# A change to a kernel

A Trainium2 kernel in raw Bass. Each change is traced through the code before it is run; then its result is given, and at the end why.

## The inputs

The reference program's inputs, by name, type and shape:

~~~text
x: float32 [4, 1024, 256]
ctx_2048: float32 [4, 64, 512]
L0_attn_w_qkva: float32 [256, 768]
L0_attn_gamma: float32 [256]
L0_xattn_Wq: float32 [256, 1024]
L0_xattn_Wkv: float32 [512, 2048]
L0_xattn_null_kv: float32 [2, 64]
L0_xattn_Wout: float32 [1024, 256]
L0_xattn_ln_scale: float32 [256]
L0_xattn_ln_bias: float32 [256]
L0_ffn_w_gate: float32 [1024, 256]
L0_ffn_w_up: float32 [1024, 256]
L0_ffn_w_down: float32 [256, 1024]
~~~

## The kernel

This version passes the check below. Parts that the changes do not touch are left out, as marked.

~~~python
from contextlib import ExitStack
import concourse.bass as bass
from concourse import mybir
F32 = mybir.dt.float32
F32R = mybir.dt.float32r
BF16 = mybir.dt.bfloat16
I16 = mybir.dt.int16
ALU = mybir.AluOpType
ACT = mybir.ActivationFunctionType
AX = mybir.AxisListType
P = 128
MAGIC = 12582912.0
QMAX = 127.0
CLIP = 1e-5
def decoder_layer(nc, x, ctx_in, w_qkva, gamma, Wq, Wkv, null_kv, Wout, ln_scale, ln_bias,
                  w_gate, w_up, w_down, out):
    B, N, D = x.shape
    MK, CTX = ctx_in.shape[1:]
    INNER = Wq.shape[1]
    DH = null_kv.shape[1]
    H = INNER // DH
    FI = w_gate.shape[0]
    T = B * N // P
    TB = N // P
    KD = D // P
# ... lines 26 to 28 left out
    HC = INNER // P
    J = MK + 1
    HB = H // 2
    CC = CTX // P
    FC = FI // P
    BM = B * MK
    assert (KD, GT, DH, MK, H, N // GN) == (2, 4, 64, 64, 16, 2) and BM == 256 and HB * MK == 512
    x_t = x.rearrange("b n d -> (b n) d").rearrange("(t p) d -> p t d", p=P)
    out_t = out.rearrange("b n d -> (b n) d").rearrange("(t p) d -> p t d", p=P)
    with ExitStack() as stack:
        def sbuf(name, shape, dt=F32):
            return stack.enter_context(nc.sbuf_tensor(name, shape, dt))
        def sem(name):
            return stack.enter_context(nc.semaphore(name))
        psum = stack.enter_context(nc.psum_tensor("psum", [P, 8, 512], F32))
        def bank(b, n=512):
            return psum[:, b, 0:n]
        def banks(b, n):
# ... lines 47 to 53 stand in the diff
        wuT = sbuf("wuT", [P, KD, FI], BF16)
        wdT = sbuf("wdT", [P, FC, D], BF16)
        ident = sbuf("ident", [P, P])
# ... lines 57 to 63 stand in the diff
        lb_bc = sbuf("lb_bc", [P, D])
        gcol = sbuf("gcol", [P, KD])
        st1 = sbuf("st1", [P, GT, 6])
        mv1 = sbuf("mv1", [P, GT, 2])
        pw_in = sbuf("pw_in", [P, 2 * GT])
        pw_out = sbuf("pw_out", [P, 2 * GT])
        nrm = sbuf("nrm", [P, 3, GT])
        r1 = sbuf("r1", [P, 2, GT])
        nmr1 = sbuf("nmr1", [P, 2, GT])
        st2 = sbuf("st2", [P, GT, 6])
        mv2 = sbuf("mv2", [P, GT, 2])
        ve2 = sbuf("ve2", [P, GT])
        nulls = sbuf("nulls", [P, 2])
# ... lines 77 to 83 stand in the diff
        st3 = sbuf("st3", [P, 6])
        mv3 = sbuf("mv3", [P, 2, 2])
        sc3 = sbuf("sc3", [P, 2, 3])
        st4 = sbuf("st4", [P, 2, 6])
        mv4 = sbuf("mv4", [P, 2, 2])
        sc4 = sbuf("sc4", [P, 2, 3])
# ... lines 90 to 97 stand in the diff
            w1hi = early.enter_context(nc.sbuf_tensor("w1hi", [P, KD, 3 * D], F32R))
            w1lo = early.enter_context(nc.sbuf_tensor("w1lo", [P, KD, 3 * D], F32R))
            xT1hi = early.enter_context(nc.sbuf_tensor("xT1hi", [P, 2, KD, GN], F32R))
            xT1lo = early.enter_context(nc.sbuf_tensor("xT1lo", [P, 2, KD, GN], F32R))
            region_b = early.enter_context(nc.sbuf_tensor("region_b", [P, 2048 + 9216], F32))
        Mhi = sbuf("Mhi", [P, KD, B, H * MK], F32R)
        Mlo = sbuf("Mlo", [P, KD, B, H * MK], F32R)
        region_c = sbuf("region_c", [P, 4096])
# ... lines 106 to 120 left out
        c = carve(region_c, [("sg", FI), ("h", FI), ("n", 2 * D // 2),
                             ("nq", FI // 2), ("nhT", FI // 2), ("wsum", D)])
        wsum = c["wsum"]
        hid3 = [c["sg"], c["h"]]
# ... lines 125 to 143 left out
        WN = FI * D // P
        raw = [region_w[:, i * WN:(i + 1) * WN] for i in range(3)]
# ... lines 146 to 148 left out
        s = carve(region_d, [("y", 2 * D), ("z", 2 * D), ("nT", 2 * D // 2), ("nh", FI // 2), ("free", D),
                             ("xn", 4 * D), ("e", 2 * H * J), ("p", 2 * H * MK), ("pT", HC * P),
                             ("nhT", FI // 2)])
        xn2 = s["xn"].rearrange("p (r d) -> p r d", r=4)
        e2 = s["e"].rearrange("p (r n) -> p r n", r=2)
# ... lines 154 to 157 left out
        nT3 = s["nT"].bitcast(BF16).rearrange("p (r k n) -> p r k n", r=2, k=KD)
        nh3 = s["nh"].bitcast(BF16)
        nh_end = s["xn"][:, 0:FI // 2].bitcast(BF16)
# ... lines 161 to 222 left out
        vnull_ready = sem("vnull_ready")
        absum_done = sem("absum_done")
        tot_psum = sem("tot_psum")
        wscale_done = sem("wscale_done")
# ... lines 227 to 234 left out
        sim_psum = sem("sim_psum")
        max_done = sem("max_done")
        shift_done = sem("shift_done")
        sim_sub = sem("sim_sub")
        exp_done = sem("exp_done")
# ... lines 240 to 244 left out
        pT0_ready = sem("pT0_ready")
        pT1_ready = sem("pT1_ready")
# ... lines 247 to 267 left out
        hw_done = sem("hw_done")
# ... lines 269 to 272 left out
        zw_done = sem("zw_done")
# ... lines 274 to 277 left out
        up_psum = sem("up_psum")
        silu_ready = sem("silu_ready")
        h_ready = sem("h_ready")
# ... lines 281 to 287 left out
        def positive(value):
            return not isinstance(value, int) or value > 0
        def registers(eng, *values):
            return [value if isinstance(value, int) else eng.to_reg(value) for value in values]
        def exists(n, count):
            return not isinstance(n, int) or 0 <= n < count
        def upto(n, count):
# ... lines 295 to 300 stand in the diff
            return n >> 1
        def batch(n):
            b = n >> (TB.bit_length() - 1)
            return b if isinstance(b, int) else b.with_bounds(min_val=0, max_val=B - 1)
        def groups(step):
            for g in range(-2, NG + 2):
                step(g, g % 2)
# ... lines 308 to 312 left out
        def _(sp):
            def load_by_columns(i, w):
                for k in range(w.shape[1] // P):
                    at = k * w.shape[0]
                    sp.dma_start(raw[i][:, at:at + w.shape[0]].rearrange("p (o c) -> p o c", c=P),
# ... lines 318 to 321 left out
            sp.dma_start(xs[:, GT * 0:GT * 1, :], x_t[:, GT * 0:GT * 1, :]).then_inc(x_loaded[0], 16)
# ... lines 323 to 327 left out
            sp.dma_start(xs[:, GT * 1:GT * 2, :], x_t[:, GT * 1:GT * 2, :]).then_inc(x_loaded[1], 16)
            sp.dma_start(xs[:, GT * 2:GT * 3, :], x_t[:, GT * 2:GT * 3, :]).then_inc(x_loaded[2], 16)
            load_by_columns(0, w_gate)
            load_by_columns(1, w_up)
            sp.dma_start(xs[:, GT * 3:, :], x_t[:, GT * 3:, :]).then_inc(x_loaded[3], 16)
# ... lines 333 to 339 left out
            for i in range(2):
                sp.dma_start(nulls[0:DH, i:i + 1], null_kv[i].rearrange("(d o) -> d o", o=1)) \
                    .then_inc(null_loaded, 16)
                sp.dma_start(nulls[DH:P, i:i + 1], null_kv[i].rearrange("(d o) -> d o", o=1)) \
# ... lines 344 to 348 left out
            sp.dma_start(ls_bc[:, :], ln_scale.rearrange("(o d) -> o d", o=1).broadcast_to([P, D])) \
                .then_inc(ln_loaded, 16)
            sp.dma_start(lb_bc[:, :], ln_bias.rearrange("(o d) -> o d", o=1).broadcast_to([P, D])) \
                .then_inc(ln_loaded, 16)
            weight_T(0, wgT)
            weight_T(1, wuT)
# ... lines 355 to 360 left out
            def transpose_z(t):
                sp.wait_ge(n3_ready, t + 1)
                if t > 1:
                    sp.wait_ge(up_psum, t - 1)
                sp.dma_start_transpose(nT3[:, t % 2, :, :], n3[:, t % 2, :]).then_inc(nT_ready[t % 2], 16)
            def store(t):
                sp.wait_ge(x3_done, t + 1)
                sp.dma_start(out_t[:, t, :], xs[:, t, :]).then_inc(stored, 16)
# ... lines 369 to 396 left out
        def _(pool):
# ... lines 398 to 401 left out
            pool.wait_ge(ident_set, 2)
            for t in (ident, ident16):
                pool.affine_select(out=t[:, :], in_=t[:, :], compare_op=ALU.not_equal, fill=1.0, base=0,
                                   pattern=[[-1, P]], channel_multiplier=1).then_inc(ident_set, 1)
            pool.memset(ones[:, :], 1.0).then_inc(consts_set, 1)
            pool.memset(ones_r[:, :].bitcast(F32), 1.0).then_inc(consts_set, 1)
            pool.memset(nvsel[:, :], 0.0).then_inc(nvsel_zero, 1)
# ... lines 409 to 415 stand in the diff
            def stage1(g, u):
                if exists(g + 2, NG):
                    pool.wait_ge(pw_in_set, 2 * (g + 2) + 2)
                    pool.tensor_tensor(pw_out[:, :], pw_in[:, :], expo[:, :], ALU.pow).then_inc(pw_done, 1)
                if exists(g - 2, NG):
                    pool.wait_ge(ve2_done, g - 1)
                    pool.tensor_tensor(rstd2[:, (g - 2) * GT:(g - 1) * GT], ve2[:, :], expo[:, 0:GT], ALU.pow) \
                        .then_inc(rstd2_done, 1)
                if exists(g - 1, COPIED):
                    pool.wait_ge(yT_copied, g)
                    rows = xs[:, (g - 1) * GT:g * GT, :]
                    pool.tensor_tensor(rows, rows, yTs, ALU.add).then_inc(x1_done, 1)
                if isinstance(g, int) and g == NG - 2:
                    pool.wait_ge(null_loaded, 64)
                    pool.tensor_scalar(nulls_neg[:, :], nulls[:, :], -1.0, 0.0, ALU.mult, ALU.add) \
                        .then_inc(nulls_negated, 1)
                    rounded(0)
                    rounded(1)
                if isinstance(g, int) and g == NG - 1:
# ... lines 435 to 441 stand in the diff
            pool.tensor_tensor(wsum, wout[:, 0, :], wout[:, 1, :], ALU.add).then_inc(wout_summed, 1)
            for pair in range(2, HC):
                pool.wait_ge(wout_summed, pair - 1)
                pool.tensor_tensor(wsum, wsum, wout[:, pair, :], ALU.add).then_inc(wout_summed, 1)
            pool.wait_ge(ln_loaded, 32)
            def add_output(t):
                v = t % 2
                pool.wait_ge(y2_ready, t + 1)
                pool.tensor_tensor(y2[:, v, :], y2[:, v, :], ls_bc[:, :], ALU.mult).then_inc(y2_scaled, 1)
                pool.wait_ge(y2_scaled, t + 1)
                pool.tensor_tensor(y2[:, v, :], y2[:, v, :], lb_bc[:, :], ALU.add).then_inc(y2_biased, 1)
                pool.wait_ge(y2_biased, t + 1)
                pool.tensor_tensor(xs[:, t, :], xs[:, t, :], y2[:, v, :], ALU.add).then_inc(x2_done, 1)
            def probabilities(t):
# ... lines 456 to 459 left out
                e = e2[:, v, :].rearrange("p (h j) -> p h j", j=J)
                pool.tensor_tensor(p2[:, v, :].rearrange("p (h j) -> p h j", j=MK), e[:, :, 0:MK],
                                   rden[:, v, :].unsqueeze(2).broadcast_to([P, H, MK]), ALU.mult) \
# ... lines 463 to 472 left out
            def deviation4(t):
# ... lines 474 to 477 left out
                pool.tensor_scalar(sc4[:, u, 0:1], mv4[:, u, 1:2], 1e-5, None, ALU.add).then_inc(ve4_done, 1)
# ... lines 479 to 481 left out
                pool.tensor_scalar(sc4[:, u, 2:3], mv4[:, u, 0:1], sc4[:, u, 1:2], -1.0, ALU.mult, ALU.mult) \
                    .then_inc(nmr4_done, 1)
            def deviation3(t):
                u = t % 2
                pool.wait_ge(mv3_done, t + 1)
                pool.tensor_scalar(sc3[:, u, 0:1], mv3[:, u, 1:2], 1e-6, None, ALU.add).then_inc(ve3_done, 1)
# ... lines 488 to 490 left out
                pool.tensor_scalar(sc3[:, u, 2:3], mv3[:, u, 0:1], sc3[:, u, 1:2], -1.0, ALU.mult, ALU.mult) \
                    .then_inc(nmr3_done, 1)
            def quantise_z(t):
                v = t % 2
                pool.wait_ge(qr_done, t + 1)
                pool.tensor_scalar(z3[:, v, :], z3[:, v, :], qr[:, v, 1:2], MAGIC, ALU.mult, ALU.add) \
# ... lines 497 to 500 left out
                pool.tensor_scalar(n3[:, v, :], z3[:, v, :], 1.0, -MAGIC, ALU.mult, ALU.add).then_inc(n3_ready, 1)
# ... lines 502 to 531 left out
        def _(act):
            act.preload_act_table(ACT.Sigmoid)
            def absum_of(i):
                act.wait_ge(ffn_loaded[i], FFN_LOADS[i])
                act.activation(tern[i], raw[i], ACT.Abs, accum_out=absum[:, i:i + 1]).then_inc(absum_done, 1)
            def stage1(g, u):
                v = 1 - u
                if exists(g - 1, COPIED):
                    act.wait_ge(yT_psum, g)
                    if positive(g - 1):
                        act.wait_ge(x1_done, g - 1)
                    act.activation(yTs, banks(6, 2).rearrange("p b (t d) -> p (b t) d", d=D), ACT.Copy) \
                        .then_inc(yT_copied, 1)
                if exists(g, NG):
                    act.wait_ge(a_psum, g + 1)
                    if positive(2 * g):
                        act.wait_ge(hid_done, 2 * g)
                    if positive(g - 1):
                        act.wait_ge(y1_done, g - 1)
                    act.activation(hid[:, u, :, :], banks(2, 2), ACT.Sigmoid).then_inc(sig_ready, 1)
                if exists(g + 1, NG):
                    act.wait_ge(xT1_psum, g + 2)
                    if positive(g):
                        act.wait_ge(q_psum, g)
                    act.activation(xT1hi[:, v, :, :], banks(0, 2), ACT.Copy).then_inc(xT1_hi, 1)
                if exists(g + 2, NG):
                    act.wait_ge(nmr1_done, g + 3)
                    if positive(g + 1):
                        act.wait_ge(xT1_psum, g + 1)
                    for t in range(GT):
                        act.activation(xn1[u][:, t, :], xs[:, (g + 2) * GT + t, :], ACT.Identity,
                                       bias=nmr1[:, u, t:t + 1], scale=r1[:, u, t:t + 1]).then_inc(xn1_done, 1)
                if g in (1, 2, 3):
                    absum_of(g - 1)
                if isinstance(g, int) and g == NG - 1:
                    act.wait_ge(ctxT_psum, 1)
                    act.activation(ctxT.rearrange("p k n -> p (k n)"), banks(0, 2).rearrange("p b n -> p (b n)"),
# ... lines 569 to 571 left out
            for k in range(KD):
                act.activation(w1hi[:, k, :], w1[:, k, :], ACT.Copy, scale=gcol[:, k:k + 1]).then_inc(w1_hi, 1)
            groups(stage1)
            act.preload_act_table(ACT.Exp)
            act.wait_ge(wqT_psum, 1)
            act.activation(wqT[:, 0:HC // 2, :].rearrange("p c n -> p (c n)"),
                           banks(2, 2).rearrange("p b n -> p (b n)"), ACT.Copy, scale=DH ** -0.5) \
# ... lines 579 to 581 left out
            def put_kvT(i):
                act.wait_ge(fT_psum, i + 1)
                if positive(i - 3):
                    act.wait_ge(fold_psum, i - 3 if i - 4 < HC else HC + (i - 4 - HC) // 2 + 1)
                null = 0 if i < HC else 1
                act.activation(kvT[:, i % 4, :], bank(i % 2, BM), ACT.Identity, bias=nulls_neg[:, null:null + 1]) \
                    .then_inc(kvT_ready, 1)
            def put_keys_hi(i):
                act.wait_ge(fold_psum, i + 1)
                for half_ in range(2):
                    at = slot_of(2 * i + half_) * MK
                    act.activation(Mhi[:, :, :, at:at + MK],
                                   bank(2 + 2 * (i % 2) + half_).rearrange("p (k b j) -> p k b j", k=KD, b=B),
                                   ACT.Copy).then_inc(m_hi, 1)
            def put_values_second(q):
# ... lines 597 to 599 left out
                for half_ in range(2):
                    act.activation(VW[:, 2:4, 2 * q + half_, :], bank(3 + 2 * half_).rearrange("p (b n) -> p b n", b=2),
                                   ACT.Copy).then_inc(vw_second, 1)
            def norm2(n, slot):
                act.activation(xn2[:, slot, :], xs[:, n, :], ACT.Identity, bias=nmr2[:, bass.ds(n, 1)],
                               scale=rstd2[:, bass.ds(n, 1)]).then_inc(xn2_ready, 1)
            def norm2_pair(q, r):
                if positive(q - 1):
# ... lines 608 to 610 left out
            def xT2_pair(q, r):
                act.wait_ge(xT2_psum, q + 1)
                if positive(4 * q - 4):
                    act.wait_ge(sim_psum, 4 * q - 4)
                act.activation(xT2hi[:, r, :, :], bank(6).rearrange("p (k n) -> p k n", k=KD), ACT.Copy) \
                    .then_inc(xT2_ready, 1)
            def norm_out(n, v):
                act.wait_ge(nmr3_done, n)
                if positive(n - 2):
                    act.wait_ge(x2_done, n - 2)
                act.activation(y2[:, v, :], bank(7, D), ACT.Identity, bias=sc3[:, v, 2:3],
                               scale=sc3[:, v, 1:2]).then_inc(y2_ready, 1)
            def silu_gate(n, v):
                if n < T - 1:
                    act.preload_act_table(ACT.Silu)
                act.wait_ge(gate_psum, n - 4)
# ... lines 627 to 634 stand in the diff
                else:
                    act.wait_ge(qrh_done, t - (T - 6) + 1)
                if t > 0:
                    act.wait_ge(nh_ready, t)
                act.wait_ge(h_ready, t + 1)
                act.activation(nq3, hid3[t % 2], ACT.Copy, scale=qr[:, t % 2, 0:1]).then_inc(hq_done, 1)
            def norm3(n, v):
                act.wait_ge(nmr4_done, n - 2)
                if positive(n - 4):
                    act.wait_ge(n3_ready, n - 4)
                act.activation(z3[:, v, :], xs[:, n - 3, :], ACT.Identity, bias=sc4[:, v, 2:3],
                               scale=sc4[:, v, 1:2]).then_inc(z_ready, 1)
# ... lines 647 to 664 left out
            def stages2_3(n, u4):
# ... lines 666 to 669 left out
                if n == 0:
                    act.wait_ge(vnull_psum, 1)
                    act.activation(vnull[:, :], psum[0:NR, 7, 0:D], ACT.Copy).then_inc(vnull_hi, 1)
                if exists(n, T):
                    act.wait_ge(pT0_psum, n + 1)
                    if positive(n):
                        act.wait_ge(out_psum, n)
                    act.activation(pT[:, 0:HC // 2, :], bank(4).rearrange("p (c n) -> p c n", n=P), ACT.Copy) \
                        .then_inc(pT0_ready, 1)
                    act.wait_ge(pT1_psum, n + 1)
                    act.activation(pT[:, HC // 2:HC, :], bank(5).rearrange("p (c n) -> p c n", n=P), ACT.Copy) \
                        .then_inc(pT1_ready, 1)
                if exists(n - 5, T):
                    silu_gate(n, v)
                if exists(n - 6, T):
                    quantise_h(n - 6)
                if exists(n - 3, T):
                    norm3(n, v)
                if exists(n, T - 5) or n == -1:
                    act.wait_ge(xT2_psum, (n + 1) // 2 + 1)
                    norm2(n + 5, (n + 5) % 4)
# ... lines 691 to 698 stand in the diff
            norm3(T + 1, (T - 2) % 2)
            quantise_h(T - 6)
            silu_gate(T + 1, (T - 4) % 2)
            norm_out(T, (T - 1) % 2)
            quantise_h(T - 5)
            silu_gate(T + 2, (T - 3) % 2)
            norm3(T + 2, (T - 1) % 2)
# ... lines 706 to 712 left out
            act.activation(nhT3[(T - 1) % 2][:, 0:FC // 2, :].rearrange("p k n -> p (k n)"),
                           bank(4).bitcast(BF16)[:, 0:FI // 2], ACT.Copy).then_inc(last_T, 1)
        @block.vector
        def _(dve):
            def ternary(i):
                dve.wait_ge(round_done, i + 1)
                dve.tensor_scalar(tern[i], raw[i], 1.0, -1.0, ALU.min, ALU.max).then_inc(tern_ready, 1)
            def stats2(g):
                dve.wait_ge(x1_done, g + 1)
                for t in range(GT):
                    dve.bn_stats(st2[:, t, :], xs[:, g * GT + t, :]).then_inc(st2_done, 1)
# ... lines 724 to 727 left out
                dve.tensor_scalar(ve2[:, :], mv2[:, :, 1], 1e-5, None, ALU.add).then_inc(ve2_done, 1)
            def shift2(g):
                dve.wait_ge(rstd2_done, g + 1)
                dve.scalar_tensor_tensor(out=nmr2[:, g * GT:(g + 1) * GT], in0=mv2[:, :, 0], scalar=-1.0,
                                         in1=rstd2[:, g * GT:(g + 1) * GT], op0=ALU.mult, op1=ALU.mult) \
                    .then_inc(nmr2_done, 1)
            def xT1_lesser(g, slot):
                dve.wait_ge(xT1_hi, g + 1)
                dve.tensor_tensor(xT1lo[:, slot, :, :], banks(0, 2), xT1hi[:, slot, :, :].bitcast(F32),
                                  ALU.subtract).then_inc(xT1_ready, 1)
            def stage1(g, u):
                v = 1 - u
                if exists(g + 2, NG):
                    dve.wait_ge(x_loaded[min(g + 2, 3) if isinstance(g, int) else 3], 16)
                    for t in range(GT):
                        dve.bn_stats(st1[:, t, :], xs[:, (g + 2) * GT + t, :]).then_inc(st1_done, 1)
# ... lines 744 to 749 left out
                    dve.tensor_scalar(pw_in[:, 0:GT], mv1[:, :, 1], 1e-5, None, ALU.add).then_inc(pw_in_set, 1)
# ... lines 751 to 756 left out
                if exists(g - 1, NG) and g - 1 >= COPIED:
                    rows = xs[:, (g - 1) * GT:g * GT, :]
                    dve.wait_ge(yT_psum, g)
                    dve.tensor_tensor(rows, rows, banks(6, 2).rearrange("p b (t d) -> p (b t) d", d=D), ALU.add) \
                        .then_inc(x1_done, 1)
                if exists(g + 2, NG):
                    dve.wait_ge(pw_done, g + 3)
                    dve.scalar_tensor_tensor(out=nrm[:, 0, :], in0=pw_out[:, 0:GT], scalar=D ** 0.5,
                                             in1=pw_out[:, GT:2 * GT], op0=ALU.mult, op1=ALU.mult) \
# ... lines 766 to 771 left out
                    if positive(GT * (g + 1)):
                        dve.wait_ge(xn1_done, GT * (g + 1))
                    dve.scalar_tensor_tensor(out=r1[:, u, :], in0=pw_out[:, 0:GT], scalar=D ** 0.5,
                                             in1=nrm[:, 2, :], op0=ALU.mult, op1=ALU.mult) \
                        .then_inc(r1_done, 1)
                    dve.wait_ge(r1_done, g + 3)
                    dve.scalar_tensor_tensor(out=nmr1[:, u, :], in0=mv1[:, :, 0], scalar=-1.0, in1=r1[:, u, :],
                                             op0=ALU.mult, op1=ALU.mult).then_inc(nmr1_done, 1)
                if isinstance(g, int) and g == -2:
                    for k in range(KD):
                        dve.wait_ge(w1_hi, k + 1)
                        dve.scalar_tensor_tensor(out=w1lo[:, k, :], in0=w1[:, k, :], scalar=gcol[:, k:k + 1],
                                                 in1=w1hi[:, k, :].bitcast(F32), op0=ALU.mult,
                                                 op1=ALU.subtract).then_inc(w1_split, 1)
# ... lines 786 to 789 left out
                if exists(g, NG):
# ... lines 791 to 794 left out
                    for k in range(KD):
                        dve.tensor_tensor_scan(out=hid[:, u, k, :], data0=hid[:, u, k, :], data1=bank(4 + k),
                                               initial=hid[:, v, k, GN - 1:GN] if u == 1 else 0.0,
                                               op0=ALU.mult, op1=ALU.add).then_inc(hid_done, 1)
                if exists(g + 1, NG) and not (isinstance(g, int) and g == -1):
                    xT1_lesser(g + 1, v)
                if exists(g, NG):
                    dve.wait_ge(q_psum, g + 1)
                    dve.wait_ge(hid_done, 2 * g + 2)
                    if positive(g - 1):
                        dve.wait_ge(yT_psum, g - 1)
                    dve.tensor_tensor(y1[:, u, :, :], banks(2, 2), hid[:, u, :, :], ALU.mult) \
                        .then_inc(y1_done, 1)
                if isinstance(g, int) and g == NG - 1:
                    ternary(1)
                if isinstance(g, int) and g == NG:
                    dve.wait_ge(wqT_psum, 2)
                    dve.tensor_scalar(wqT[:, HC // 2:HC, :].rearrange("p c n -> p (c n)"),
                                      banks(4, 2).rearrange("p b n -> p (b n)"), DH ** -0.5, None, ALU.mult) \
                        .then_inc(wqT1_ready, 1)
                if exists(g - 2, NG):
# ... lines 816 to 824 stand in the diff
                for half_ in range(2):
                    at = slot_of(2 * i + half_) * MK
                    dve.wait_ge(m_hi, 2 * i + half_ + 1)
                    dve.tensor_tensor(Mlo[:, :, :, at:at + MK],
                                      bank(2 + 2 * (i % 2) + half_).rearrange("p (k b j) -> p k b j", k=KD, b=B),
                                      Mhi[:, :, :, at:at + MK].bitcast(F32), ALU.subtract).then_inc(m_lo, 1)
            def put_values_first(q):
# ... lines 832 to 834 left out
                for half_ in range(2):
                    dve.tensor_copy(VW[:, 0:2, 2 * q + half_, :], bank(2 + 2 * half_).rearrange("p (b n) -> p b n", b=2)) \
                        .then_inc(vw_first, 1)
            def xT2_lesser(q, r):
                dve.wait_ge(xT2_ready, q + 1)
                dve.tensor_tensor(xT2lo[:, r, :, :], bank(6).rearrange("p (k n) -> p k n", k=KD), xT2hi[:, r, :, :].bitcast(F32),
                                  ALU.subtract).then_inc(xT2_lo_ready, 1)
            for i in range(HC):
                put_keys_lo(i)
            xT2_lesser(0, 0)
            for q in range(HC // 2):
                put_values_first(q)
                if q == 1:
                    xT2_lesser(1, 1)
            def softmax_half(n, hh, u):
                scores = bank(hh).rearrange("p (h j) -> p h j", j=MK)
# ... lines 851 to 864 stand in the diff
                    .then_inc(den_done, 1)
            def exp_sum_reciprocal(n, slot):
                dve.wait_ge(den_done, n + 1)
                dve.reciprocal(rden[:, slot, :], den[:, :]).then_inc(rden_done, 1)
            def hidden_layer(n, v):
# ... lines 870 to 884 stand in the diff
                if t > 1:
                    dve.wait_ge(nmr4_done, t - 1)
                dve.bn_stats(st4[:, t % 2, :], xs[:, t, :]).then_inc(st4_done, 1)
            def mean4(t):
                dve.wait_ge(st4_done, t + 1)
                dve.bn_aggr(mv4[:, t % 2, :], st4[:, t % 2, :]).then_inc(mv4_done, 1)
            def z_max(t):
# ... lines 892 to 894 left out
            def scales(t, hidden_too):
                v = t % 2
                both = slice(0 if hidden_too else 1, 2)
                dve.wait_ge(zmax_done, t + 1)
                if hidden_too:
                    dve.wait_ge(hmax_done, t - 1)
                dve.tensor_scalar(qs[:, v, both], amax[:, v, both], CLIP, 1.0 / QMAX, ALU.max, ALU.mult) \
# ... lines 902 to 908 stand in the diff
                dve.tensor_scalar(qs[:, v, 0:1], amax[:, v, 0:1], CLIP, 1.0 / QMAX, ALU.max, ALU.mult) \
# ... lines 910 to 920 stand in the diff
                u, v = u4 % 2, 1 - u4 % 2
                head = isinstance(n, int) and n < 5
                if exists(n + 2, T):
                    softmax_half(n + 2, 0, u)
                if head and exists(n + 1, T):
                    exp_sum(n + 1, v)
                    exp_sum_reciprocal(n + 1, v)
                if exists(n + 2, T) and not filling(n):
# ... lines 929 to 936 stand in the diff
                    xT2_lesser(half(n) + 2, u4 // 2)
                if not head and exists(n + 1, T):
                    exp_sum(n + 1, v)
                if exists(n - 2, T):
                    stats4(n - 2)
                if not head and exists(n + 1, T):
                    exp_sum_reciprocal(n + 1, v)
# ... lines 944 to 951 left out
                    hidden_max(n, v)
                if exists(n, T):
                    dve.wait_ge(out_psum, n + 1)
                    dve.bn_stats(st3[:, :], bank(7, D)).then_inc(st3_done, 1)
                    dve.wait_ge(st3_done, n + 1)
                    dve.bn_aggr(mv3[:, u, :], st3[:, :]).then_inc(mv3_done, 1)
                if n < T - 1:
# ... lines 959 to 966 stand in the diff
            def last_values(t):
                hidden_layer(t + 5, t % 2)
            def last_max(t):
                hidden_max(t + 5, t % 2)
            z_max(T - 3)
            scales(T - 3, False)
            stats4(T - 2)
# ... lines 974 to 1001 left out
            row = hid3[(T - 1) % 2]
            dve.wait_ge(qrh_done, 6)
            dve.tensor_scalar(row, row, qr[:, (T - 1) % 2, 0:1], MAGIC, ALU.mult, ALU.add).then_inc(last_scaled, 1)
            dve.wait_ge(last_scaled, 1)
            dve.wait_ge(nhT_ready[(T - 1) % 2], 16 * ((T - 1) // 2))
            dve.tensor_scalar(nh_of(T - 1), row, 1.0, -MAGIC, ALU.mult, ALU.add).then_inc(last_quantised, 1)
# ... lines 1008 to 1010 left out
            dve.tensor_copy(nhT3[(T - 1) % 2][:, FC // 2:FC, :].rearrange("p k n -> p (k n)"),
                            bank(6).bitcast(BF16)[:, FI // 2:FI]).then_inc(last_T, 1)
# ... lines 1013 to 1015 left out
        def _(pe):
            def group(dst, terms):
                for i, (lhsT, rhs) in enumerate(terms):
                    mm = pe.matmul(dst, lhsT, rhs, start=i == 0, stop=i == len(terms) - 1)
                return mm
            pe.wait_ge(ident_set, 4)
            pe.wait_ge(consts_set, 4)
            def stage1(g, u):
                v = 1 - u
                def project(part, k, b):
# ... lines 1026 to 1028 left out
                    for i, (lhsT, rhs) in enumerate(terms):
                        if i == 2 * KD:
                            pe.wait_ge(xT1_ready, g + 1)
                        mm = pe.matmul(bank(b), lhsT, rhs, start=i == 0, stop=i == len(terms) - 1)
                    return mm
                if exists(g, NG):
                    pe.wait_ge(w1_split, KD)
                    pe.wait_ge(xT1_hi, g + 1)
                    if positive(2 * g):
                        pe.wait_ge(hid_done, 2 * g)
                    project(1, 0, 4)
                if exists(g - 1, NG):
                    pe.wait_ge(y1_done, g)
# ... lines 1042 to 1048 stand in the diff
                            mm = pe.transpose(psum[:, 6 + t // 2, at:at + P], y1[:, v, k, t * P:(t + 1) * P],
                                              ident[:, :])
                    mm.then_inc(yT_psum, 1)
                if exists(g, NG):
                    if positive(g):
                        pe.wait_ge(y1_done, g)
                    project(2, 0, 2)
                    project(2, 1, 3).then_inc(a_psum, 1)
                    project(1, 1, 5).then_inc(kv_psum, 1)
                if exists(g + 1, NG):
                    if positive(g + 1):
                        pe.wait_ge(xT1_ready, g + 1)
                    for t in range(GT):
                        pe.wait_ge(xn1_done, GT * (g + 1) + t + 1)
                        for k in range(KD):
                            mm = pe.transpose(psum[:, k, t * P:(t + 1) * P], xn1[v][:, t, k * P:(k + 1) * P],
                                              ident[:, :])
                    mm.then_inc(xT1_psum, 1)
# ... lines 1067 to 1070 left out
                if isinstance(g, int) and g == NG - 1:
                    pe.wait_ge(ctx_loaded, 16)
                    pe.wait_ge(xT1_ready, NG)
                    for k in range(CC):
                        for r in range(2):
                            mm = pe.transpose(psum[:, k // 2, (k % 2) * BM + r * P:(k % 2) * BM + (r + 1) * P],
                                              ctx_raw[:, r, k * P:(k + 1) * P], ident[:, :])
                    mm.then_inc(ctxT_psum, 1)
                if g == 5:
                    pe.wait_ge(absum_done, 3)
                    pe.wait_ge(yT_copied, 5)
                    group(bank(6, 3), [(ones[:, :], absum[:, :])]).then_inc(tot_psum, 1)
            groups(stage1)
            def wq_T(part):
                for c_ in range(part * HC // 2, (part + 1) * HC // 2):
                    for k in range(KD):
                        mm = pe.transpose(psum[:, 2 + c_ // 2, (c_ % 2) * D + k * P:(c_ % 2) * D + (k + 1) * P],
                                          wq_raw[:, k, c_ * P:(c_ + 1) * P], ident[:, :])
                mm.then_inc(wqT_psum, 1)
            def kv_T(i):
                pe.wait_ge(ctxT_ready, 1)
                pe.wait_ge(wk_loaded if i < HC else wv_loaded, 16)
                if positive(i - 1):
                    pe.wait_ge(kvT_ready, i - 1)
                w, pair = (wk if i < HC else wv), i % HC
                group(bank(i % 2, BM), [(w[:, k, pair * P:(pair + 1) * P], ctxT[:, k, :]) for k in range(CC)]) \
                    .then_inc(fT_psum, 1)
            def fold_keys(i):
# ... lines 1099 to 1101 left out
                if positive(i - 1):
                    pe.wait_ge(m_lo, 2 * (i - 1))
                first = 2 + 2 * (i % 2)
                for k in range(KD):
                    for half_ in range(2):
                        rows = slice(half_ * DH, (half_ + 1) * DH)
                        mm = pe.matmul(psum[:, first + half_, k * BM:(k + 1) * BM], wqT[rows, i, k * P:(k + 1) * P],
                                       kvT[rows, i % 4, :], start=True, stop=True)
                mm.then_inc(fold_psum, 1)
            def fold_values(q):
# ... lines 1112 to 1118 left out
                for b in range(B):
                    for half_ in range(2):
                        for column in range(2):
                            rows, pair = slice(half_ * DH, (half_ + 1) * DH), 2 * q + column
                            mm = pe.matmul(psum[column * MK:(column + 1) * MK, 2 + 2 * half_ + b // 2,
                                                (b % 2) * D:(b % 2 + 1) * D],
                                           kvT[rows, pair % 4, b * MK:(b + 1) * MK], wout[rows, pair, :],
                                           start=True, stop=True)
                mm.then_inc(fold_psum, 1)
            def null_values():
                pe.wait_ge(nv_set, 2)
                pe.wait_ge(wout_summed, HC - 1)
                pe.matmul(psum[0:NR, 7, 0:D], nvsel[:, :], wsum, start=True, stop=True).then_inc(vnull_psum, 1)
            def pair_T(q, r):
                pe.wait_ge(xn2_ready, 2 * q + 2)
                if positive(q):
                    pe.wait_ge(xT2_lo_ready, q)
                for k in range(KD):
                    for t in range(2):
                        mm = pe.transpose(psum[:, 6, k * 2 * P + t * P:k * 2 * P + (t + 1) * P],
                                          xn2[:, 2 * r + t, k * P:(k + 1) * P], ident[:, :])
                mm.then_inc(xT2_psum, 1)
# ... lines 1141 to 1154 left out
                if q + 1 < HC // 2:
                    kv_T(HC + 2 * q + 2)
                fold_values(q)
                if q + 1 < HC // 2:
                    kv_T(HC + 2 * q + 3)
                if q == 0:
                    pair_T(1, 1)
            def scores_half(n, hh, u4, q, b):
# ... lines 1163 to 1170 stand in the diff
                    .then_inc(sim_psum, 1)
            pe.wait_ge(m_lo, 2 * HC)
            for i in range(3):
                pe.wait_ge(wT_ready[i], 16)
# ... lines 1175 to 1198 stand in the diff
                    scores_half(n + 2, 0, (u4 + 2) % 4, half(n + 2 - u), batch(n + 2))
                    if n == 0:
                        null_values()
                    if not filling(n):
                        scores_half(n + 2, 1, (u4 + 2) % 4, half(n + 2 - u), batch(n + 2))
                else:
                    gate_up(n, v)
                if exists(n, T):
                    if n == 0:
                        pe.wait_ge(vw_first, HC)
                        pe.wait_ge(vw_second, HC)
# ... lines 1210 to 1215 stand in the diff
                    if positive(n):
                        pe.wait_ge(pT1_ready, n)
                    if positive(n - 7):
                        pe.wait_ge(x3_done, n - 7)
                    for i in range(HC // 2):
                        at = (HC // 2 + i) * P
                        mm = pe.transpose(psum[:, 5, i * P:(i + 1) * P], p2[:, u, at:at + P], ident[:, :])
                    mm.then_inc(pT1_psum, 1)
# ... lines 1224 to 1227 left out
                if exists(n, T):
                    if positive(n):
                        pe.wait_ge(y2_ready, n)
                    if n == 0:
                        pe.wait_ge(vnull_ready, 1)
                    pe.matmul(bank(7, D), ones_r[:, :], vnull[:, :], start=True, stop=False)
                    pe.wait_ge(pT0_ready, n + 1)
                    for pair in range(HC // 2):
                        pe.matmul(bank(7, D), pT[:, pair, :], VW[:, batch(n), pair, :], start=False, stop=False)
                if exists(n, T):
                    pe.wait_ge(pT1_ready, n + 1)
                    for pair in range(HC // 2, HC):
                        mm = pe.matmul(bank(7, D), pT[:, pair, :], VW[:, batch(n), pair, :], start=False,
                                       stop=pair == HC - 1)
                    mm.then_inc(out_psum, 1)
# ... lines 1243 to 1257 left out
            pe.wait_ge(pT0_ready, T)
            for half_ in range(2):
                for k in range(half_ * FC // 2, (half_ + 1) * FC // 2):
                    mm = pe.transpose(bank(4 + 2 * half_).bitcast(BF16)[:, k * P:(k + 1) * P],
                                      nh_of(T - 1)[:, k * P:(k + 1) * P], ident16[:, :])
                mm.then_inc(last_psum, 1)
# ... lines 1264 to 1266 left out
            group(bank(5, D), [(nhT3[(T - 1) % 2][:, k, :], wdT[:, k, :]) for k in range(FC)]).then_inc(down_psum, 1)
# ... lines 1268 to 1285 left out
~~~

## The check

Each version is built for the chip and then run in the instruction-level simulator with its race detector on. The run must end, and the outputs must be finite and agree with the reference within bounds. A version can fail by a data race, a semaphore race, a deadlock, NaN or inf, wrong values, a read of memory that it has not written, or a refusal by the build. The simulator fills memory that was never written with NaN and refuses most reads of bytes that still belong to an earlier tile.

## Change 1, to the kernel above

~~~diff
--- before.py
+++ after.py
@@ -47,7 +47,7 @@
             return psum[:, b:b + n, :]
         xs = sbuf("xs", [P, T, D])
         VW = sbuf("VW", [P, B, HC, D])
-        NR = DH // 2 + 1
+        NR = P
         vnull = sbuf("vnull", [NR, D], F32R)
         ones_r = sbuf("ones_r", [NR, P], F32R)
         wgT = sbuf("wgT", [P, KD, FI], BF16)
@@ -57,7 +57,7 @@
         ident16 = sbuf("ident16", [P, P], BF16)
         ones = sbuf("ones", [P, P])
         expo = sbuf("expo", [P, 2 * GT])
-        wscale = sbuf("wscale", [P, 3])
+        wscale = sbuf("wscale", [P, 4])
         rstd2 = sbuf("rstd2", [P, T])
         nmr2 = sbuf("nmr2", [P, T])
         ls_bc = sbuf("ls_bc", [P, D])
@@ -77,7 +77,7 @@
         nulls_neg = sbuf("nulls_neg", [P, 2])
         nvsel = sbuf("nvsel", [P, NR])
         absum = sbuf("absum", [P, 3])
-        wrecip = sbuf("wrecip", [P, 3])
+        wrecip = sbuf("wrecip", [P, 4])
         mx = sbuf("mx", [P, 2, H // 2])
         den = sbuf("den", [P, H])
         rden = sbuf("rden", [P, 2, H])
@@ -90,8 +90,7 @@
         amax = sbuf("amax", [P, 2, 2])
         qs = sbuf("qs", [P, 2, 2])
         qr = sbuf("qr", [P, 2, 2])
-        zw = sbuf("zw", [P, 4, 2])
-        hw = sbuf("hw", [P, 4])
+        hzw = sbuf("hzw", [P, 4, 4])
         with ExitStack() as early:
             region_w = early.enter_context(nc.sbuf_tensor("region_w", [P, KD * B * H * MK], F32))
             region_a = early.enter_context(nc.sbuf_tensor("region_a", [P, GT * D + 4 * KD * GN], F32))
@@ -295,6 +294,8 @@
             return min(n, count) if isinstance(n, int) else n
         def filling(n):
             return isinstance(n, int) and 0 <= n < 5
+        def gate_bank(n):
+            return 4 if n < T - 2 else 0
         def nh_of(t):
             return nh_end if t >= T - 6 and t % 2 == 0 else nh3
         def half(n):
@@ -409,7 +410,7 @@
             pool.wait_ge(consts_set, 2)
             def rounded(i):
                 pool.wait_ge(wrecip_done, 1)
-                pool.tensor_scalar(raw[i], raw[i], wrecip[:, i:i + 1], MAGIC, ALU.mult, ALU.add) \
+                pool.tensor_scalar(raw[i], raw[i], wrecip[:, (2, 3, 0)[i]:(2, 3, 0)[i] + 1], MAGIC, ALU.mult, ALU.add) \
                     .then_inc(magic_added, 1)
                 pool.wait_ge(magic_added, i + 1)
                 pool.tensor_scalar(raw[i], raw[i], 1.0, -MAGIC, ALU.mult, ALU.add).then_inc(round_done, 1)
@@ -435,7 +436,7 @@
                     rounded(2)
             groups(stage1)
             pool.wait_ge(nvsel_zero, 1)
-            for row in (0, NR - 1):
+            for row in (0, DH // 2):
                 pool.tensor_copy(nvsel[:, row:row + 1], nulls[:, 1:2]).then_inc(nv_set, 1)
             pool.wait_ge(wout_loaded, 16)
             pool.wait_ge(q_psum, NG)
@@ -627,8 +628,8 @@
                 act.wait_ge(zw_done, n - 4)
                 if positive(n - 6):
                     act.wait_ge(hq_done, n - 6)
-                act.activation(hid3[v], banks(2, 2).rearrange("p b n -> p (b n)"), ACT.Silu,
-                               scale=zw[:, (n - 5) % 4, 0:1]).then_inc(silu_ready, 1)
+                act.activation(hid3[v], banks(gate_bank(n), 2).rearrange("p b n -> p (b n)"), ACT.Silu,
+                               scale=hzw[:, (n - 5) % 4, 2:3]).then_inc(silu_ready, 1)
             def quantise_h(t):
                 if t < T - 6:
                     act.wait_ge(qr_done, t + 3)
@@ -691,8 +692,9 @@
                 if even:
                     xT2_pair(half(n) + 2, u4 // 2)
                 if exists(n + 2, T):
+                    act.wait_ge(shift_done, n + 3)
                     act.wait_ge(sim_sub, 2 * (n + 2) + 2)
-                    act.activation(e2[:, u, :], e2[:, u, :], ACT.Exp).then_inc(exp_done, 1)
+                    act.activation(e2[:, u, :], e2[:, u, :], ACT.Exp, scale=-1.0).then_inc(exp_done, 1)
             steps(stages2_3)
             norm3(T, (T - 3) % 2)
             silu_gate(T, (T - 5) % 2)
@@ -816,9 +818,11 @@
                     shift2(g - 2)
                 if g == 5:
                     dve.wait_ge(tot_psum, 1)
-                    dve.tensor_scalar(wscale[:, :], bank(6, 3), 1.0 / (FI * D), CLIP, ALU.mult, ALU.max) \
+                    dve.tensor_scalar(wscale[:, 2:4], bank(6, 2), 1.0 / (FI * D), CLIP, ALU.mult, ALU.max) \
                         .then_inc(wscale_done, 1)
-                    dve.wait_ge(wscale_done, 1)
+                    dve.tensor_scalar(wscale[:, 0:2], psum[:, 6, 2:3].broadcast_to([P, 2]), 1.0 / (FI * D), CLIP,
+                                      ALU.mult, ALU.max).then_inc(wscale_done, 1)
+                    dve.wait_ge(wscale_done, 2)
                     dve.reciprocal(wrecip[:, :], wscale[:, :]).then_inc(wrecip_done, 1)
             groups(stage1)
             def put_keys_lo(i):
@@ -851,14 +855,17 @@
                 e = e2[:, u, hh * HB * J:(hh + 1) * HB * J].rearrange("p (h j) -> p h j", j=J)
                 dve.wait_ge(sim_psum, 2 * n + hh + 1)
                 if hh == 0:
+                    if positive(n):
+                        dve.wait_ge(shift_done, n)
                     if positive(n - 1):
                         dve.wait_ge(p_ready, n - 1)
                 dve.tensor_reduce(mx[:, hh, :], scores, AX.X, ALU.max).then_inc(max_done, 1)
                 dve.wait_ge(max_done, 2 * n + hh + 1)
-                dve.tensor_scalar(e[:, :, MK], mx[:, hh, :], 0.0, -1.0, ALU.max, ALU.mult).then_inc(shift_done, 1)
-                dve.wait_ge(shift_done, 2 * n + hh + 1)
-                dve.tensor_tensor(e[:, :, 0:MK], scores, e[:, :, MK].unsqueeze(2).broadcast_to([P, HB, MK]), ALU.add) \
-                    .then_inc(sim_sub, 1)
+                if hh == 1:
+                    null = e2[:, u, :].rearrange("p (r h j) -> p r h j", r=2, j=J)[:, :, :, MK]
+                    dve.tensor_scalar(null, mx[:, :, :], 0.0, None, ALU.max).then_inc(shift_done, 1)
+                dve.scalar_tensor_tensor(out=e[:, :, 0:MK], in0=mx[:, hh, :].unsqueeze(2).broadcast_to([P, HB, MK]),
+                                         scalar=0.0, in1=scores, op0=ALU.max, op1=ALU.subtract).then_inc(sim_sub, 1)
             def exp_sum(n, slot):
                 dve.wait_ge(exp_done, n + 1)
                 dve.tensor_reduce(den[:, :], e2[:, slot, :].rearrange("p (h j) -> p h j", j=J), AX.X, ALU.add) \
@@ -870,15 +877,15 @@
                 dve.wait_ge(up_psum, n - 4)
                 dve.wait_ge(zw_done, n - 4)
                 dve.wait_ge(silu_ready, n - 4)
-                dve.scalar_tensor_tensor(out=hid3[v], in0=banks(0, 2).rearrange("p b n -> p (b n)"),
-                                         scalar=zw[:, (n - 5) % 4, 1:2], in1=hid3[v], op0=ALU.mult, op1=ALU.mult) \
+                dve.scalar_tensor_tensor(out=hid3[v], in0=banks(2, 2).rearrange("p b n -> p (b n)"),
+                                         scalar=hzw[:, (n - 5) % 4, 3:4], in1=hid3[v], op0=ALU.mult, op1=ALU.mult) \
                     .then_inc(h_ready, 1)
             def hidden_max(n, v):
                 dve.wait_ge(h_ready, n - 4)
                 dve.tensor_reduce(amax[:, v, 0:1], hid3[v], AX.X, ALU.max, apply_absolute_value=True) \
                     .then_inc(hmax_done, 1)
-            def hidden_weight(n, v):
-                dve.tensor_scalar(hw[:, (n - 5) % 4:(n - 5) % 4 + 1], qs[:, v, 0:1], wscale[:, 2:3], None, ALU.mult) \
+            def hidden_weight(t, v):
+                dve.tensor_scalar(hzw[:, (t + 2) % 4, 0:1], qs[:, v, 0:1], wscale[:, 0:1], None, ALU.mult) \
                     .then_inc(hw_done, 1)
             def stats4(t):
                 dve.wait_ge(x2_done, t + 1)
@@ -902,7 +909,13 @@
                     .then_inc(qs_done, 1)
                 dve.wait_ge(qs_done, t + 1)
                 dve.reciprocal(qr[:, v, both], qs[:, v, both]).then_inc(qr_done, 1)
-                dve.tensor_scalar(zw[:, t % 4, :], wscale[:, 0:2], qs[:, v, 1:2], None, ALU.mult).then_inc(zw_done, 1)
+                if hidden_too:
+                    dve.tensor_tensor(hzw[:, t % 4, :].rearrange("p (r c) -> p r c", r=2),
+                                      wscale[:, :].rearrange("p (r c) -> p r c", r=2),
+                                      qs[:, v, :].unsqueeze(2).broadcast_to([P, 2, 2]), ALU.mult).then_inc(zw_done, 1)
+                else:
+                    dve.tensor_scalar(hzw[:, t % 4, 2:4], wscale[:, 2:4], qs[:, v, 1:2], None, ALU.mult) \
+                        .then_inc(zw_done, 1)
             def scale_h(t):
                 v = t % 2
                 dve.wait_ge(hmax_done, t + 1)
@@ -910,11 +923,14 @@
                     .then_inc(qsh_done, 1)
                 dve.wait_ge(qsh_done, t - (T - 6) + 1)
                 dve.reciprocal(qr[:, v, 0:1], qs[:, v, 0:1]).then_inc(qrh_done, 1)
-                hidden_weight(t + 5, v)
+                hidden_weight(t, v)
             def residual(n):
-                dve.wait_ge(hw_done, n + 1)
+                if n < T - 6:
+                    dve.wait_ge(zw_done, n + 3)
+                else:
+                    dve.wait_ge(hw_done, n - (T - 6) + 1)
                 dve.wait_ge(down_psum, n + 1)
-                dve.scalar_tensor_tensor(out=xs[:, n, :], in0=bank(5, D), scalar=hw[:, n % 4:n % 4 + 1],
+                dve.scalar_tensor_tensor(out=xs[:, n, :], in0=bank(5, D), scalar=hzw[:, (n + 2) % 4, 0:1],
                                          in1=xs[:, n, :], op0=ALU.mult, op1=ALU.add) \
                     .then_inc(x3_done, 1)
             def stages2_3(n, u4):
@@ -929,8 +945,8 @@
                     softmax_half(n + 2, 1, u)
                 if n == 0:
                     dve.wait_ge(vnull_hi, 1)
-                    lo = vnull[NR - 1:NR, :]
-                    dve.tensor_tensor(lo, psum[NR - 1:NR, 7, 0:D], lo.bitcast(F32), ALU.subtract).then_inc(vnull_ready, 1)
+                    lo = vnull[DH // 2:DH // 2 + 1, :]
+                    dve.tensor_tensor(lo, psum[DH // 2:DH // 2 + 1, 7, 0:D], lo.bitcast(F32), ALU.subtract).then_inc(vnull_ready, 1)
                 if filling(n):
                     softmax_half(n + 2, 1, u)
                 if u == 1 and exists(n, T - 3):
@@ -959,8 +975,6 @@
                     if exists(n - 3, T):
                         z_max(n - 3)
                         scales(n - 3, exists(n - 5, T))
-                    if exists(n - 5, T):
-                        hidden_weight(n, v)
                     if exists(n - 7, T):
                         residual(n - 7)
             steps(stages2_3)
@@ -1042,7 +1056,7 @@
                     if positive(g - 1):
                         pe.wait_ge(yT_copied if g - 2 < COPIED else x1_done, g - 1)
                     if g == 6:
-                        pe.wait_ge(wscale_done, 1)
+                        pe.wait_ge(wscale_done, 2)
                     for t in range(GT):
                         for k in range(KD):
                             at = (t % 2) * D + k * P
@@ -1163,8 +1177,6 @@
                 pe.wait_ge(xT2_lo_ready, q + 1)
                 if positive(2 * n - 1 + hh):
                     pe.wait_ge(sim_sub, 2 * n - 1 + hh)
-                if positive(n - 7):
-                    pe.wait_ge(h_ready, n - 7)
                 group(bank(hh), [(xT[:, (u4 // 2) % 2, k, (u4 % 2) * P:(u4 % 2 + 1) * P],
                                   m[:, k, b, hh * HB * MK:(hh + 1) * HB * MK])
                                  for k in range(KD) for xT, m in ((xT2hi, Mhi), (xT2hi, Mlo), (xT2lo, Mhi))]) \
@@ -1175,24 +1187,35 @@
             def down(t, n):
                 pe.wait_ge(nhT_ready[t % 2], 16 * (t // 2 + 1))
                 pe.wait_ge(pT1_ready, upto(n + 1, T))
+                if positive(n - 4):
+                    pe.wait_ge(silu_ready, min(n - 4, T - 7))
                 if t > 0:
                     pe.wait_ge(x3_done, t)
                 group(bank(5, D), [(nhT3[t % 2][:, k, :], wdT[:, k, :]) for k in range(FC)]).then_inc(down_psum, 1)
             def gate_up(n, slot, down_between=None):
                 pe.wait_ge(nT_ready[slot], 16 * ((n - 5) // 2 + 1))
+                def up():
+                    if positive(n - 5):
+                        pe.wait_ge(h_ready, n - 5)
+                    for j in range(2):
+                        mm = group(bank(2 + j), [(nT3[:, slot, k, :], wuT[:, k, j * 512:(j + 1) * 512]) for k in range(KD)])
+                    mm.then_inc(up_psum, 1)
+                if n < T - 2:
+                    up()
+                else:
+                    pe.wait_ge(sim_sub, 2 * T)
                 if positive(n - 5):
                     pe.wait_ge(silu_ready, n - 5)
                 for j in range(2):
-                    mm = group(bank(2 + j), [(nT3[:, slot, k, :], wgT[:, k, j * 512:(j + 1) * 512]) for k in range(KD)])
+                    if n < T - 2:
+                        pe.wait_ge((pT0_ready, pT1_ready)[j], n + 1)
+                    mm = group(bank(gate_bank(n) + j),
+                               [(nT3[:, slot, k, :], wgT[:, k, j * 512:(j + 1) * 512]) for k in range(KD)])
                 mm.then_inc(gate_psum, 1)
                 if down_between is not None:
                     down(down_between, T)
-                if positive(n - 5):
-                    pe.wait_ge(h_ready, n - 5)
-                for j in range(2):
-                    pe.wait_ge(sim_sub, upto(2 * n + 5 + j, 2 * T))
-                    mm = group(bank(j), [(nT3[:, slot, k, :], wuT[:, k, j * 512:(j + 1) * 512]) for k in range(KD)])
-                mm.then_inc(up_psum, 1)
+                if n >= T - 2:
+                    up()
             def stages2_3(n, u4):
                 u, v = u4 % 2, 1 - u4 % 2
                 if exists(n + 2, T):
@@ -1210,6 +1233,8 @@
                     pe.wait_ge(p_ready, n + 1)
                     if positive(n):
                         pe.wait_ge(pT0_ready, n)
+                    if positive(n - 5):
+                        pe.wait_ge(silu_ready, min(n - 5, T - 7))
                     for i in range(HC // 2):
                         mm = pe.transpose(psum[:, 4, i * P:(i + 1) * P], p2[:, u, i * P:(i + 1) * P], ident[:, :])
                     mm.then_inc(pT0_psum, 1)
~~~

### Trace

1. Hunks in order.
   - `NR = P` widens `vnull`, `ones_r`, `nvsel`; the second null row stays at `DH // 2` = 32.
   - `wscale`, `wrecip` get 4 columns; `zw` and `hw` merge into `hzw` [P,4,4].
   - `gate_bank(n)`: 4 for n < T-2, else 0.
   - `rounded` picks columns (2, 3, 0).
   - Silu reads `banks(gate_bank(n), 2)`, scale `hzw` column 2. Exp waits `shift_done` and uses scale -1.
   - `wscale` takes two writes and `wscale_done` reaches 2.
   - `softmax_half`: one shift per n; the subtraction fuses max and subtract.
   - `hidden_layer` reads banks 2, 3 and column 3; `hidden_weight`, `scales`, `residual` use `hzw`.
   - PE: scores lose the `h_ready` wait; `down` and the pT0 transposes gain `silu_ready`; `gate_up` puts up in banks 2, 3 and, for n < T-2, issues it first.

2. Null rows. `nvsel` is fully zeroed, then columns 0 and 32 are set, so `psum[0:NR, 7, 0:D]` is zero except rows 0 and 32. ACT copies all 128 rows; DVE waits `vnull_hi` and replaces row 32 by the remainder. `ones_r[:, :]` is set whole. The product is row 0 plus row 32, as before. Start partition 32 is a quadrant start. SBUF growth is 380 B for `nvsel`, 8 B for the two scale tiles and 16 B for `hzw`; the total cannot be formed.

3. Scales. `wscale[:, 2:4]` takes bank 6 columns 0 and 1 (gate, up); `wscale[:, 0:2]` takes column 2 (down) twice. The reciprocal waits for 2, and PE at g == 6 waits for 2 before reusing bank 6. `rounded(0)`, `(1)`, `(2)` read 2, 3, 0: gate, up, down. This agrees.

4. Softmax values. The fused instruction gives max(mx,0) - score, and the null column holds max(mx,0). Exp with scale -1 gives exp(score - max) and exp(-max). Only `scores` is in PSUM, so there is one PSUM input. `null` is [P,2,8], matching `mx`.

5. Is `mx` overwritten too early? For token n, hh = 0, DVE waits `shift_done` n, so shifts 0..n-1 are done. The other reader is the subtraction (n-1, 0); `sim_psum` 2n+1 comes from scores that waited `sim_sub` 2n-1, which is that subtraction. For hh = 1 the scores waited 2n. At n = 0 nothing is pending. The hh = 1 shift follows `max_done` 2n+2, so both halves are present. Exp of token n+2 waits `shift_done` n+3 and `sim_sub` 2n+6: both right. Reuse of `e2` keeps `p_ready` n-1. Closed.

6. `hzw` columns. `scales(t)` with `hidden_too` multiplies columns 0:2 by `qs` h (token t-2) and 2:4 by `qs` z (token t). `residual(n)` reads slot (n+2) % 4, so t = n+2, and waits `zw_done` n+3, exactly that increment. Tokens 0 and 1 of z write only 2:4; `residual(0)` reads slot 2, written whole at t = 2. The loop's calls with `hidden_too` end at n = T-2, t = T-5, hidden token T-7. From T-6 on, `scale_h` increments `hw_done` from 1, matching `n - (T - 6) + 1`.

7. Slot reuse. `scales(t)` at step t+3 overwrites the column 0 read by `residual(t-6)` at step t+1. PE's pT1 at step t+2 waits `x3_done` t-5, and DVE then waits `out_psum`, so that read is over. Column 2's reader, silu of t-4, precedes the silu of t-2, which `hmax_done` t-1 implies. The tail's exact call order is partly left out; the depth is still four.

8. Does a gate in banks 4, 5 meet other users? At n = 5, gate waits `pT0_ready` 6, then `pT1_ready` 6, so ACT has emptied both banks. At n = 6, pT0 waits `silu_ready` 1, the silu of step 5; pT1 follows it on the same PE queue. At a middle step, `down` waits `silu_ready` n-4, this step's own silu, hence it presumes gate was issued before it; the calls are in left-out lines. The previous down in bank 5 is drained, since pT1 waited `x3_done` n-7. The last gate here is n = T-3, count T-7, and both `min(..., T - 7)` caps match. The caps need integer n; `if n < T - 1` in the passing `silu_gate` already compares n directly.

9. Banks 0 to 3. Up in 2, 3 waits `h_ready` n-5, the previous step's hidden layer, the only reader now. The first up, n = 5, follows `vw_first`/`vw_second` HC. Scores alone use banks 0, 1 until T-2, so the removed `h_ready` wait guarded only the old up banks; `sim_sub` 2n-1+hh covers the scores. Gate at T-2 waits `sim_sub` 2T, then `silu_ready` n-5 on later trips.

10. The moved up raises a sharper question. SP's `transpose_z(t)` overwrites `nT3[t % 2]` after `up_psum` t-1, token t-2's up, but gate of t-2 now reads that slot after up. Is the gate finished? SP also waits `n3_ready` t+1, which depends on z of token t. ACT produces it in `norm3` at step t+3, after `silu_gate(t+3)` waited `gate_psum` t-1, token t-2's gate. For t = 2, step 5 waits `gate_psum` 1. The last early up is n = T-3, token T-8, overwritten by t = T-6 at step T-3, still in the loop with silu before norm3. In the tail norm3(T) precedes silu_gate(T), but there up is issued last, so `up_psum` covers gate. The Trainium skill's PSUM page says MATMULs start and complete in program order, which that relies on.

11. Deadlock? At step n, up needs DVE's hidden layer of step n-1, which needs silu n-1 and gate n-1, both earlier. Gate needs pT copies of step n, which ACT makes before its silu. `down` then needs silu n, whose needs are gate n, `zw_done` n-4 (DVE step n-2) and `hq_done` n-6. Exp of ACT step n-1 needs DVE's softmax of step n-1, whose scores PE issues at that step's start. At T-2, `sim_sub` 2T comes from DVE step T-3, before its hidden layer. No cycle appears.

12. Weighing. No fault was found. The riskiest access is gate reading `nT3` after `up_psum` has fired; the silu's `gate_psum` wait ahead of `norm3`, with `n3_ready`, closes it, and the T-2 switch covers the tail. Residual doubt lies in left-out call order and space. The forecast is a pass.

Verdict before the run: it passes the check (chance of passing: 84 in 100).

### Result

The version passed the check. It also gave the right result on a Trainium2 chip.

## Why change 1 passed

A near version failed with a data race:

~~~text
RaceCondition: Single-core race (core 0)
WRITE(mx) without proper synchronization with prior op READ(mx) which is DVE instruction #274, but this WRITE is only synchronized with DVE instructions through #273.
Prior Instruction I-2967 : DVE TensorScalarPtr wait:S[max_done]>=2 out=[dt.float32@region_d_set+3136:[[9216, 128], [65, 16]]] in=[dt.float32@mx_set:[[16, 128], [1, 16]], 0] op0=AluOpType.max reverse0=False op1=AluOpType.bypass reverse1=False apply_transpose=False is_tensor_scalar_addr=False is_scalar_tensor_tensor=False is_tensor_tensor_scan=False negate_second_output=False  update:S[shift_done]++1
[cut]
~~~

From that version to this one:

~~~diff
--- before.py
+++ after.py
@@ -856,4 +856,6 @@
                 dve.wait_ge(sim_psum, 2 * n + hh + 1)
                 if hh == 0:
+                    if positive(n):
+                        dve.wait_ge(shift_done, n)
                     if positive(n - 1):
                         dve.wait_ge(p_ready, n - 1)
~~~

The easiest break is in `mx` reuse. One shift per token now reads both halves: `dve.tensor_scalar(null, mx[:, :, :], 0.0, None, ALU.max)`. The next token's hh = 0 reduce rewrites `mx[:, 0, :]`.

For n = 1, that reduce waits `sim_psum` 3. Its scores waited `sim_sub` 1, the hh = 0 subtraction of token 0, which is issued before the shift. Nothing there covers the shift. The added `dve.wait_ge(shift_done, n)`, 1 at n = 1, does.

The near version differs only by that wait and its guard. Its message names the shift as prior reader: I-2967, `wait:S[max_done]>=2`, updating `shift_done`. The write to `mx` was synchronized only through #273, while the read is #274. The writer is likely token 1's hh = 0 reduce.

Before the change, each half's subtraction waited for its own shift, so `sim_sub` carried the order.

The rule comes from the message: between two compute instructions of the Vector engine, a later write needs a wait or an explicit drain that covers the earlier read. The Vector engine page measures stale same-engine reads after writes. The near version's behaviour on a chip: not run.

The trace in hindsight. The forecast was right. Step 5 decided it: it names `shift_done` n as covering shifts 0..n-1, and `sim_sub` 2n-1 and 2n as covering the subtractions; both recount correctly. One clause of step 11 is too wide: in steps 0 to 4 `if not filling(n)` keeps the hh = 1 scores from the step's start, so only the hh = 0 scores are issued there. Its conclusion stands.

Step 12 picked the gate's read of `nT3` as riskiest, whereas the near run failed on `mx`. The distances in steps 7 and 10 also recount: `residual(t-6)` falls at step t+1, and `gate_psum` t-1 at step t+3. Steps 7, 8 and 10 lean partly on left-out calls. The pass settles the doubts on call order and space for the build and simulator; the correct chip run adds a correct result there.

To carry over. When a per-half step is merged into one instruction that reads both halves of a reused buffer, recount whether the next write's existing waits reach that merged read. A wait on an earlier-issued reader of the same buffer does not cover it.
